# A change to a kernel

A Trainium2 kernel in raw Bass. Each change is traced through the code before it is run; then its result is given, and at the end why.

## The inputs

The reference program's inputs, by name, type and shape:

~~~text
L0_attn_x: float32 [16, 256, 256]
L0_attn_W_in: float32 [9248, 256]
L0_attn_conv_w: float32 [512, 1, 4]
L0_attn_conv_b: float32 [512]
L0_attn_A_log: float32 [32]
L0_attn_D_param: float32 [512]
L0_attn_dt_bias: float32 [32]
L0_attn_W_out: float32 [256, 512]
L0_ffn_gate_w: float32 [8, 256]
L0_ffn_w_up: float32 [704, 256]
L0_ffn_w_gate: float32 [704, 256]
L0_ffn_w_down: float32 [256, 704]
L0_ffn_up_A: float32 [8, 16, 256]
L0_ffn_up_B: float32 [8, 704, 16]
L0_ffn_gate_A: float32 [8, 16, 256]
L0_ffn_gate_B: float32 [8, 704, 16]
L0_ffn_down_A: float32 [8, 16, 704]
L0_ffn_down_B: float32 [8, 256, 16]
~~~

## The kernel

This version passes the check below. Parts that the changes do not touch are left out, as marked.

~~~python
import math
from contextlib import ExitStack
import concourse.bass as bass
from concourse import mybir
F32 = mybir.dt.float32
F32R = mybir.dt.float32r
ACT = mybir.ActivationFunctionType
ALU = mybir.AluOpType
AX_X = mybir.AxisListType.X
P = 128
SEQS, SEQ, DM = 16, 256, 256
TOK = SEQS * SEQ
TILES = TOK // P
KT = DM // P
H, HD, N = 32, 16, 128
DI = H * HD
CT = DI // P
TAPS = 4
GH = 4
GROUPS = H // GH
GCH = GH * HD
PH = 2
PCH = PH * HD
CPS = SEQ // P
BLK = 512
NBLK = TOK // BLK
TPB = BLK // P
E, R = 8, 16
HID = 704
HT = (HID + P - 1) // P
HP = HT * P
FULL = HID // P
LAST = HID - FULL * P
EPS = 1e-5
LORA_ALPHA = 2.0
NEG = -1.0e30
def f32(ap):
    return ap.bitcast(F32)
class Scope:
# ... lines 40 to 42 left out
    def sb(self, name, shape, dt=F32):
        return self.ctx.enter_context(self.nc.sbuf_tensor(f"{self.stage}_{name}", shape, dt))
    def bank(self, name):
        return self.ctx.enter_context(self.nc.psum_tensor(f"{self.stage}_{name}", [P, 512], F32))
    def sem(self, name):
        made = self.nc.alloc_semaphore(f"{self.stage}_{name}")
        self.over.append(made)
        return made
def three_passes(pe, out, wh, wl, xh, xl, start, stop, skip=False):
    pe.matmul(out, wh, xh, start=start, stop=False, skip_group_check=skip)
    pe.matmul(out, wh, xl, start=False, stop=False, skip_group_check=skip)
    return pe.matmul(out, wl, xh, start=False, stop=stop, skip_group_check=skip)
def at_least(eng, sem, value):
    if not isinstance(value, int) or value > 0:
        eng.wait_ge(sem, value)
def finish_moments(v, st, mean, rstd, stats_done, step, var_ready, root_done, rstd_done):
    v.wait_ge(stats_done, TILES)
    v.tensor_tensor(mean[:], st[:, :, 1], st[:, :, 4], ALU.add).then_inc(step, 1)
    v.tensor_tensor(rstd[:], st[:, :, 1], st[:, :, 4], ALU.subtract).then_inc(step, 1)
    v.wait_ge(step, 2)
    v.tensor_scalar(mean[:], mean[:], 0.5, None, ALU.mult).then_inc(step, 1)
    v.scalar_tensor_tensor(rstd[:], rstd[:], 0.25, rstd[:], ALU.mult, ALU.mult).then_inc(step, 1)
    v.tensor_tensor(st[:, :, 0], st[:, :, 2], st[:, :, 5], ALU.add).then_inc(step, 1)
    v.wait_ge(step, 5)
    v.scalar_tensor_tensor(rstd[:], st[:, :, 0], 1.0 / DM, rstd[:], ALU.mult, ALU.add).then_inc(step, 1)
    v.wait_ge(step, 6)
    v.tensor_scalar(rstd[:], rstd[:], EPS, None, ALU.add).then_inc(var_ready, 1)
    v.wait_ge(root_done, 1)
    v.reciprocal(rstd[:], rstd[:]).then_inc(rstd_done, 1)
    v.wait_ge(rstd_done, 1)
def stage_heads(nc, d, keep):
# ... lines 74 to 79 stand in the diff
        VSTEP = 2 * PCH + HD
        LW = SEQ + P
        ncumT = sc.sb("cumT", [P, TILES, H])
# ... lines 83 to 85 left out
        w_h = [sc.sb(f"w_h{j}", [P, KT, 2 * N], F32R) for j in range(GH)]
        w_l = [sc.sb(f"w_l{j}", [P, KT, 2 * N], F32R) for j in range(GH)]
        bc = [sc.sb(f"bc{k}", [P, 2, 2, BLK], F32R) for k in range(2)]
        with ExitStack() as later:
            sl = Scope(nc, later, "hd")
            cum = [sl.sb("cum0", [P, GH, BLK])]
# ... lines 92 to 101 left out
        with ExitStack() as later:
# ... lines 103 to 106 left out
            wgate = Weights(sl, "gate", [
# ... lines 108 to 111 left out
        with ExitStack() as later:
# ... lines 113 to 116 left out
            yst = [sl.sb(f"yst{k}", [PCH, BLK]) for k in range(4)]
# ... lines 118 to 126 left out
        st = sc.sb("st", [P, TILES, 6])
        PAD = TAPS - 1
        vbuf = [sc.sb(f"vbuf{k}", [P, PAD + SEQ]) for k in range(2)]
        shift = sc.sb("shift", [P, TILES])
        taps = sc.sb("taps", [P, CT, TAPS])
        conv_b = sc.sb("conv_b", [P, CT])
# ... lines 133 to 142 stand in the diff
        PB = 2
        x_in = [sc.sem(f"x_in{c}") for c in range(8)]
        stats_done, step, var_ready, root_done, rstd_done, norm_ready = (
            sc.sem(n) for n in ("stats_done", "step", "var_ready", "root_done", "rstd_done", "norm_ready"))
        small_in, pad_ready = sc.sem("small_in"), sc.sem("pad_ready")
        xn0_ready, xn1_ready, tr_done, xhi_done, xlo_done = (
            sc.sem(n) for n in ("xn0_ready", "xn1_ready", "tr_done", "xhi_done", "xlo_done"))
        v_done, acc_done, vbuf_done, dt_done, dt_evac, conv_step, pconv_step, silu_done = (
            sc.sem(n) for n in ("v_done", "acc_done", "vbuf_done", "dt_done", "dt_evac", "conv_step",
                                "pconv_step", "silu_done"))
        vt_done, vtok_c0, vtok_c1 = (sc.sem(n) for n in ("vt_done", "vtok_c0", "vtok_c1"))
        vT_out = [sc.sem(f"vT_out{k}") for k in range(2)]
        vtok_out = [sc.sem(f"vtok_out{k}") for k in range(2)]
        carry_ones, carry_ready, a_exp, na_done = (
            sc.sem(n) for n in ("carry_ones", "carry_ready", "a_exp", "na_done"))
        az_done, ex_done, ln_done, sp_done, ld_done, cum_done, cumtr_done, cumT_done = (
# ... lines 159 to 161 left out
        const_in, zeroed = sc.sem("const_in"), sc.sem("zeroed")
# ... lines 163 to 166 left out
        y_out = [sc.sem(f"y_out{k}") for k in range(4)]
        w_hi, w_lo = sc.sem("w_hi"), sc.sem("w_lo")
        dif_done, msk_done, exp_done, vh_done, vp_done = (
            sc.sem(n) for n in ("dif_done", "msk_done", "exp_done", "vh_done", "vp_done"))
        p_done, bh_done, bl_done, c_done = (sc.sem(n) for n in ("p_done", "bh_done", "bl_done", "c_done"))
        mt_done, mh_done, ml_done, pv_done, ylo_done, yhi_done, y_evac = (
            sc.sem(n) for n in ("mt_done", "mh_done", "ml_done", "pv_done", "ylo_done", "yhi_done", "y_evac"))
# ... lines 174 to 178 left out
        PARTS = (slice(0, CUT), slice(CUT, TILES))
        SLOTS = SEQS + 1
        MIDSLOT = 10
# ... lines 182 to 187 stand in the diff
        def chunk(c):
            return slice(c * W, (c + 1) * W)
        def place(t):
            i = t // GH
            return i, i // NBLK, i % NBLK, t % GH
# ... lines 193 to 197 left out
        def _(sp):
# ... lines 199 to 223 left out
            def load(i):
# ... lines 225 to 234 left out
                for s in range(2):
                    sp.dma_start(vst[k][:, CPS * s:CPS * (s + 1), :],
                                 d["val"][2 * q + s, :, :, g * GCH:(g + 1) * GCH]).then_inc(v_in[k], 16)
            def load_vT(i):
                g, q, k = i // NBLK, i % NBLK, i % 2
                at_least(sp, yhi_done, 2 * (i - 1))
# ... lines 241 to 252 stand in the diff
                             (a_log, "a_log")):
                sp.dma_start(dst[:], d[src]).then_inc(small_in, 16)
            wval.load(sp)
# ... lines 256 to 261 left out
            sp.dma_start(d_param[:], d["d_param"].rearrange("(a c) g -> c a g", c=PCH)).then_inc(const_in, 16)
# ... lines 263 to 295 left out
        def _(pool):
# ... lines 297 to 325 left out
            def diag(k, part):
                row = GH * VSTEP
# ... lines 328 to 372 left out
        def _(pe):
# ... lines 374 to 455 left out
            def value(t, s, c, low):
                i, g, q, j = place(t)
                bank = ps_y[t // PH % 2]
# ... lines 459 to 502 left out
            def values(t):
                i, g, q, j = place(t)
                bank_free(t)
                pe.wait_ge(ml_done, 2 * (t + 1))
                for s in range(2):
                    for c in range(CPS):
# ... lines 509 to 514 stand in the diff
                if t == 0:
                    pe.wait_ge(cumT_done, CPS)
                    project_dt(SEQS - 1)
                if t in (2, 3):
                    transpose_values(SEQS - 4 + t)
                if t in (4, 10, 15):
                    c = (4, 10, 15).index(t) + 1
# ... lines 522 to 531 stand in the diff
                act.wait_ge(var_ready, part + 1)
                act.activation(rstd[:, PARTS[part]], rstd[:, PARTS[part]], ACT.Sqrt).then_inc(root_done, 1)
            def normalise(s):
                t = s * CPS
                act.wait_ge(norm_ready, 1 if t < CUT else 2)
                at_least(act, tr_done, s - 1)
                act.activation(xn[s % 2][:, 0, :], x_sb[:, t, :], ACT.Identity, bias=shift[:, t:t + 1],
                               scale=rstd[:, t:t + 1]).then_inc(xn0_ready, 1)
            def silu(m):
# ... lines 541 to 544 left out
                act.activation(vs[m % 2][:], acc[m % 2][:], ACT.Silu).then_inc(silu_done, 1)
# ... lines 546 to 549 left out
            def step_sizes(n):
                act.wait_ge(dt_done, n + 1)
                rows = slice(H * (n % 2), H * (n % 2 + 1))
# ... lines 553 to 628 left out
            for t in range(UNITS + 1):
                if t < UNITS:
# ... lines 631 to 633 left out
                    act.activation(bc[t % 2][:, 0, 0, :], ps_p[2 * t % PB][:], ACT.Copy).then_inc(bh_done, 1)
# ... lines 635 to 637 left out
                    act.activation(bc[t % 2][:, 0, 1, :], ps_p[(2 * t + 1) % PB][:], ACT.Copy).then_inc(bh_done, 1)
                    if t == 0:
                        step_sizes(SEQS - 1)
                        silu(SEQS - 1)
                        exponential(0)
                    if t in (2, 3):
# ... lines 644 to 649 stand in the diff
                        act.wait_ge(mt_done, 2 * (t - 1) + s + 1)
                        act.activation(m_h[(t - 1) % 2][:, s, :], ps_c[s][:, 0:LW], ACT.Copy).then_inc(mh_done, 1)
# ... lines 652 to 656 left out
                if t == 7:
                    for c in range(2, CH):
                        decay_ln(c)
                if t in (8, 12):
                    decay_scale(t // 4)
# ... lines 662 to 668 stand in the diff
                for t in range(first, end):
                    if t % 4 == 0:
                        v.wait_ge(x_in[t // 4], 16)
                    v.bn_stats(st[:, t, :], x_sb[:, t, :]).then_inc(stats_done, 1)
            def finish_moments(part):
# ... lines 674 to 676 left out
                v.tensor_tensor(m, t[:, :, 1], t[:, :, 4], ALU.add).then_inc(step, 1)
                v.tensor_tensor(r, t[:, :, 1], t[:, :, 4], ALU.subtract).then_inc(step, 1)
                v.wait_ge(step, at + 2)
                v.tensor_scalar(m, m, 0.5, None, ALU.mult).then_inc(step, 1)
                v.scalar_tensor_tensor(r, r, 0.25, r, ALU.mult, ALU.mult).then_inc(step, 1)
                v.tensor_tensor(t[:, :, 0], t[:, :, 2], t[:, :, 5], ALU.add).then_inc(step, 1)
# ... lines 683 to 769 left out
            def evacuate(h):
# ... lines 771 to 774 left out
                v.scalar_tensor_tensor(yst[h % 4][:], vT[i % 2][:, a, :], d_param[:, a, i // NBLK:i // NBLK + 1],
                                       ps_y[h % 2][0:PCH, :], ALU.mult, ALU.add).then_inc(yhi_done, 1)
            v.wait_ge(const_in, 32)
            for t in range(UNITS + 1):
                if t < UNITS:
                    i, g, q, j = place(t)
                    for b in range(2):
                        v.wait_ge(bh_done, 2 * t + b + 1)
                        v.tensor_tensor(bc[t % 2][:, 1, b, :], ps_p[(2 * t + b) % PB][:], f32(bc[t % 2][:, 0, b, :]),
                                        ALU.subtract).then_inc(bl_done, 1)
                    if t in (2, 3):
# ... lines 786 to 791 stand in the diff
                        v.wait_ge(c_done, 2 * (t - 1) + s + 1)
                        v.tensor_tensor(ps_c[s][:, 0:LW], ps_c[s][:, 0:LW], dec[(t - 1) % 3][:, s, :], ALU.mult
# ... lines 794 to 797 left out
                    for s in range(2):
                        v.wait_ge(mh_done, 2 * (t - 1) + s + 1)
                        v.tensor_tensor(m_l[(t - 1) % 2][:, s, :], ps_c[s][:, 0:LW], f32(m_h[(t - 1) % 2][:, s, :]),
                                        ALU.subtract).then_inc(ml_done, 1)
                if t in (0, 7, 11):
                    decay_softplus((0, 7, 11).index(t) + 1)
                if t in (2, 9, 13):
                    decay_scan((2, 9, 13).index(t) + 1)
                if t in (4, 11, 15):
                    decay_rows((4, 11, 15).index(t) + 1, ps_o[0][:, 0:SEQ])
# ... lines 808 to 814 stand in the diff
        self.raws = [sc.sb(f"{name}_{label}", list(hi.shape)) for label, hi, _, _ in items]
        self.loaded = [sc.sem(f"{name}_{label}_loaded") for label, _, _, _ in items]
        self.zeroed, self.hi_done, self.lo_done = (
            sc.sem(f"{name}_{n}") for n in ("zeroed", "hi_done", "lo_done"))
    def zero(self, pool):
        for raw in self.raws:
            pool.memset(raw[:], 0.0).then_inc(self.zeroed, 1)
    def load(self, sp):
        for i, (_, _, _, loads) in enumerate(self.items):
            sp.wait_ge(self.zeroed, i + 1)
            for where, src in loads:
                sp.dma_start(self.raws[i][where], src).then_inc(self.loaded[i], 16)
    def split_hi(self, act, first=0, end=None):
        for i, (_, hi, _, loads) in list(enumerate(self.items))[first:end]:
            act.wait_ge(self.loaded[i], 16 * len(loads))
            act.activation(hi[:], self.raws[i][:], ACT.Copy).then_inc(self.hi_done, 1)
    def split_lo(self, eng):
        for i, (_, hi, lo, _) in enumerate(self.items):
            eng.wait_ge(self.hi_done, i + 1)
            eng.tensor_tensor(lo[:], self.raws[i][:], f32(hi[:]), ALU.subtract).then_inc(self.lo_done, 1)
class StagedWeights:
    def __init__(self, sc, name, items, raws):
        self.items, self.raws = items, raws
        self.names = [label for label, _, _, _ in items]
        self.loaded = [sc.sem(f"{name}_{label}_loaded") for label in self.names]
        self.hi_done, self.lo_done = (sc.sem(f"{name}_{n}") for n in ("hi_done", "lo_done"))
# ... lines 841 to 844 left out
    def split_hi(self, act, label):
        i = self.names.index(label)
        _, hi, _, loads = self.items[i]
        act.wait_ge(self.loaded[i], 16 * len(loads))
        act.activation(hi, self.raws[label], ACT.Copy).then_inc(self.hi_done, 1)
    def split_lo(self, eng, label):
        i = self.names.index(label)
        _, hi, lo, _ = self.items[i]
        eng.wait_ge(self.hi_done, i + 1)
        eng.tensor_tensor(lo, self.raws[label], f32(hi), ALU.subtract).then_inc(self.lo_done, 1)
class Routing:
# ... lines 856 to 868 left out
        self.lg = tile(P, TILES, E)
# ... lines 870 to 879 left out
        self.small_in, self.step, self.top_done, self.hot_done, self.topT_done, self.hotT_done = (
            sc.sem(n) for n in ("small_in", "step", "top_done", "hot_done", "topT_done", "hotT_done"))
# ... lines 882 to 886 left out
    def find(self, v, p, r):
# ... lines 888 to 891 left out
        best, lg, cand, step = self.best_of[:, on], self.lg[:, on, :], self.cand[:, 0:tiles, :], self.step
# ... lines 893 to 910 left out
    def turn(self, pe, p, top_at, hot_at):
        pe.wait_ge(self.top_done, 2 * (p + 1))
        for c in range(CPS):
            last = pe.transpose(top_at[:, c * P:(c + 1) * P], self.top[p][:, c, :, :].rearrange("p r s -> p (r s)"),
                                self.ident)
        last.then_inc(self.topT_done, 1)
        pe.wait_ge(self.hot_done, 2 * (p + 1))
        for i, g in enumerate(self.groups(p)):
            last = pe.transpose(hot_at[:, i * P:(i + 1) * P],
                                self.hot[:, g * 8:(g + 1) * 8, :, :].rearrange("p t r e -> p (t r e)"), self.ident)
        last.then_inc(self.hotT_done, 1)
    def highest(self, v, p, top_at):
        v.wait_ge(self.topT_done, p + 1)
        v.tensor_reduce(self.mx[p], top_at, AX_X, ALU.max).then_inc(self.mx_step, 1)
        v.wait_ge(self.mx_step, p + 1)
        v.tensor_scalar(self.mx[p], self.mx[p], -1.0, None, ALU.mult).then_inc(self.mx_done, 1)
    def soften(self, act, p, top_at, hot_at):
        act.wait_ge(self.mx_done, p + 1)
        act.activation(self.soft[p], top_at, ACT.Exp, bias=self.mx[p], accum_out=self.tot[p]).then_inc(self.soft_exp, 1)
        act.wait_ge(self.hotT_done, p + 1)
# ... lines 931 to 933 left out
    def share(self, v, p):
# ... lines 935 to 937 left out
        v.tensor_scalar(self.soft[p], self.soft[p], self.inv[p], None, ALU.mult).then_inc(self.soft_done, 1)
# ... lines 939 to 951 left out
def stage_back(nc, d, keep, expert_items, routing):
    with ExitStack() as ctx:
        sc = Scope(nc, ctx, "bk")
        xh, xl, wg_h, wg_l = (keep[n] for n in ("xh", "xl", "wg_h", "wg_l"))
        msk0, wbc0 = keep["msk0"], keep["wbc0"]
        ident, rank, lg = routing.ident, routing.rank, routing.lg
# ... lines 958 to 960 left out
        raw_a, raw_b = sc.sb("raw_a", [P, 2048]), sc.sb("raw_b", [P, 1536])
        def two(tile, at, a, b):
# ... lines 963 to 972 left out
        gaps = (raw_b[:, HID:HP], raw_b[:, HP + FULL * P:HP + HID])
# ... lines 974 to 976 left out
        yb = [sc.sb(f"yb{k}", [P, CT, BLK]) for k in range(2)]
        sg = [sc.sb(f"sg{ct}", [P, BLK]) for ct in range(CT)]
        u_h = [sc.sb(f"u_h{k}", [P, CT, BLK], F32R) for k in range(2)]
        u_l = [sc.sb(f"u_l{k}", [P, CT, BLK], F32R) for k in range(2)]
        x_sb = [sc.sb(f"x{k}", [P, TPB, DM]) for k in range(2)]
        xn = sc.sb("xn", [P, TPB, DM])
# ... lines 983 to 997 stand in the diff
        var_ready, root_done, rstd_done, xn_ready, tr_done, hi_done, lo_done = (
            sc.sem(n) for n in ("var_ready", "root_done", "rstd_done", "xn_ready", "tr_done", "hi_done", "lo_done"))
        l_done, lT_done, lt_done, lg_done, zeroed, first_in = (
            sc.sem(n) for n in ("l_done", "lT_done", "lt_done", "lg_done", "zeroed", "first_in"))
        LASTSTEP = NBLK + 3
        block = ctx.enter_context(nc.Block())
        def live(n):
            return 0 <= n < NBLK
        def place(m):
# ... lines 1007 to 1029 stand in the diff
            sp.dma_start(ident, d["ident"]).then_inc(routing.small_in, 16)
# ... lines 1031 to 1037 stand in the diff
                    m = s - 2
                    sp.wait_ge(x_done, 2 * (m + 1))
                    sp.dma_start(d["x1"][:, m * TPB:(m + 1) * TPB, :], x_sb[m % 2][:]).then_inc(x1_out[m % 2], 16)
                    if live(s):
                        load_x(s)
                if s in LOADS:
                    labels, last, count = LOADS[s]
                    sp.wait_ge(last.lo_done, count)
                    for label in labels:
                        expert_w.load(sp, label)
                if 0 < s - 3 < NBLK:
                    m = s - 3
                    sp.wait_ge(hi_done, m + 1)
                    sp.dma_start(d["x2h"][m], f32(x2h[place(m)][:])).then_inc(x2_out[(m - 1) % 2], 16)
# ... lines 1052 to 1055 left out
                if s == 8:
                    sp.wait_ge(routing.out, routing.stored(0))
                    for r in range(2):
                        sp.dma_start(msk0[:, r, :], d["hot"][r * E:(r + 1) * E, 0:BLK].unsqueeze(1)
                                     .broadcast_to([E, R, BLK])).then_inc(first_in, 16)
                    sp.dma_start(wbc0[:], d["soft"][:, 0:BLK].partition_broadcast(P)).then_inc(first_in, 16)
            sp.wait_ge(first_in, 48)
            for k in range(2):
                sp.wait_ge(x1_out[k], 16 * (NBLK // 2))
                sp.wait_ge(x2_out[k], 32 * ((NBLK - k) // 2))
        @block.tensor
        def _(pe):
# ... lines 1068 to 1074 stand in the diff
                                            kt == 0, kt == KT - 1)
                    last.then_inc(g_done, 1)
            def project_out(m):
# ... lines 1078 to 1083 stand in the diff
                    for q in (2 * b, 2 * b + 1):
                        tok = slice(q * P, (q + 1) * P)
                        for ct in range(CT):
                            last = three_passes(pe, ps_o[b][:, (q % 2) * DM:(q % 2 + 1) * DM],
                                                u_h[k][:, ct, tok], u_l[k][:, ct, tok],
                                                wo_h[:, ct, :], wo_l[:, ct, :], ct == 0, ct == CT - 1)
                    last.then_inc(o_done, 1)
            def turn(m):
                if m == 0:
                    pe.wait_ge(routing.small_in, 32)
                pe.wait_ge(xn_ready, m + 1)
                at_least(pe, lo_done, m)
                for kt in range(KT):
                    for q in range(TPB):
                        last = pe.transpose(ps_t[kt][:, q * P:(q + 1) * P], xn[:, q, kt * P:(kt + 1) * P], ident)
                last.then_inc(tr_done, 1)
            def logits(m):
                if m == 0:
                    pe.wait_ge(route_w.lo_done, 1)
                pe.wait_ge(lo_done, m + 1)
# ... lines 1104 to 1108 left out
                last.then_inc(l_done, 1)
            def turn_logits(m):
                pe.wait_ge(lT_done, m + 1)
                at_least(pe, lg_done, m)
                if m == 3:
                    pe.wait_ge(routing.soft_exp, 1)
                    pe.wait_ge(routing.hot_copied, 1)
                for q in range(TPB):
# ... lines 1117 to 1154 stand in the diff
                        act.wait_ge(u_done, CT * s + ct + 1)
                        act.activation(u_h[s % 2][:, ct, :], yb[s % 2][:, ct, :], ACT.Copy).then_inc(uh_done, 1)
                if s == 1:
# ... lines 1158 to 1163 stand in the diff
                if live(s - 2):
                    m = s - 2
                    act.wait_ge(tr_done, m + 1)
                    at_least(act, l_done, m - 1)
                    if m > 0:
                        at_least(act, x2_out[(m - 1) % 2], 32 * ((m - 1) // 2))
                    for kt in range(KT):
                        last = act.activation(x2h[place(m)][:, kt, :], ps_t[kt][:], ACT.Copy)
                    last.then_inc(hi_done, 1)
                if s >= NBLK:
                    for label in SPLITS.get(s, ()):
                        expert_w.split_hi(act, label)
        @block.gpsimd
        def _(pool):
            for part in (raw_b[:, 0:KT * P], *gaps):
                pool.memset(part, 0.0).then_inc(zeroed, 1)
# ... lines 1180 to 1187 stand in the diff
                    expert_w.split_lo(pool, label)
        @block.vector
        def _(v):
            def low(s, ct):
                v.wait_ge(uh_done, CT * s + ct + 1)
                v.tensor_tensor(u_l[s % 2][:, ct, :], yb[s % 2][:, ct, :], f32(u_h[s % 2][:, ct, :]), ALU.subtract
                                ).then_inc(ul_done, 1)
            def normalise(m):
                k = m % 2
                v.wait_ge(root_done, m + 1)
                v.reciprocal(rstd[k][:], rstd[k][:]).then_inc(rstd_done, 1)
# ... lines 1199 to 1204 left out
            def residual(m):
                k = m % 2
                v.wait_ge(x_in[k], 16 * (m // 2 + 1))
                for b in range(2):
                    v.wait_ge(o_done, 2 * m + b + 1)
                    two = x_sb[k][:, 2 * b:2 * b + 2, :]
                    v.tensor_tensor(two, ps_o[b][:].rearrange("p (q d) -> p q d", q=2), two, ALU.add).then_inc(x_done, 1)
# ... lines 1212 to 1240 stand in the diff
                if live(s - 2):
                    normalise(s - 2)
                if live(s):
# ... lines 1244 to 1248 left out
                    routing.highest(v, 0, top_at)
                if live(s - 1):
                    residual(s - 1)
# ... lines 1252 to 1260 stand in the diff
EXPERT_WEIGHTS = (("bu", [HP], 1, 0), ("bg", [HP], 1, 768), ("au", [KT, P], 0, 0), ("ag", [KT, P], 0, 256),
                  ("wu", [KT, HP], 0, 512), ("wg", [KT, FULL * P], 1, 1536), ("da", [HT, P], 1, 2816),
                  ("wd", [HT, DM], 0, 2048), ("db", [DM], 1, 3584))
def expert_weights(xh, xl, d):
    w = {}
    for name, shape, half, at in EXPERT_WEIGHTS:
        for part, place in (("h", xh), ("l", xl)):
# ... lines 1268 to 1288 left out
def stage_experts(nc, d, w, keep, routing):
    with ExitStack() as ctx:
        sc = Scope(nc, ctx, "ffn")
# ... lines 1292 to 1295 left out
        x2h = [keep["x2h0"], sc.sb("x2h1", [P, KT, BLK], F32R)]
        x2l = [keep["x2l0"], sc.sb("x2l1", [P, KT, BLK], F32R)]
# ... lines 1298 to 1307 left out
        mix_f = [sc.sb(f"mix_f{j}", [P, BLK]) for j in range(4)]
        mix_h, mix_l = (sc.sb(n, [P, HT, BLK], F32R) for n in ("mix_h", "mix_l"))
        z_f = [keep["late"][:, r * BLK:(r + 1) * BLK] for r in range(2)]
# ... lines 1311 to 1318 stand in the diff
            [sc.sem(f"{n}{k}") for k in range(2)] for n in ("x2_in", "msk_in", "w_in", "x1_in", "out_done"))
        ax_done, mdif_done, amf_done, amh_done, aml_done = (
            sc.sem(n) for n in ("ax_done", "mdif_done", "amf_done", "amh_done", "aml_done"))
        ug0_done, ug1_done, s0_done, s1_done, p0_done, p1_done = (
            sc.sem(n) for n in ("ug0_done", "ug1_done", "s0_done", "s1_done", "p0_done", "p1_done"))
        chf_done, chh_done, chl_done, mixf_done, mixh_done, mixl_done, da_done = (
            sc.sem(n) for n in ("chf_done", "chh_done", "chl_done", "mixf_done", "mixh_done", "mixl_done",
                                "da_done"))
        zp_done, zf_done, zh_done, zl_done, fin_done, fin_evac = (
            sc.sem(n) for n in ("zp_done", "zf_done", "zh_done", "zl_done", "fin_done", "fin_evac"))
# ... lines 1329 to 1334 left out
        def gate_of(h):
            h %= HT
            return ps_g[h % 2][LAST:2 * LAST, :] if h == FULL else ps_g[h % 2][:]
        def up_of(h):
            h %= HT
# ... lines 1340 to 1350 stand in the diff
                for h in range(HT):
                    step(n, h, k)
            for n in range(2):
# ... lines 1354 to 1359 left out
        def live(n, end):
            return not isinstance(n, int) or 0 <= n < end
# ... lines 1362 to 1403 left out
        def _(pe):
            def a_x(n, k):
                at_least(pe, x2_in[k], 16 * (n + k))
                for b, (w_h, w_l) in enumerate(((au_h, au_l), (ag_h, ag_l))):
                    at_least(pe, fin_evac, 2 * (n - 2) + b + 1)
                    at_least(pe, amf_done, 4 * n)
                    for kt in range(KT):
# ... lines 1411 to 1427 stand in the diff
                if h == 5 and live(n + 1, NBLK):
                    a_x(n + 1, 1 - k)
                hid = slice(h * P, (h + 1) * P)
                if live(c, STEPS):
# ... lines 1432 to 1441 left out
                    for out, w_h, w_l, b_h, b_l, a, read in () if h == FULL else (
# ... lines 1443 to 1445 left out
                        for kt in range(KT):
                            three_passes(pe, out[:], w_h[:, kt, hid], w_l[:, kt, hid],
                                         x2h[k][:, kt, :], x2l[k][:, kt, :], kt == 0, False)
                        pe.wait_ge(aml_done, 4 * n + a + 1)
# ... lines 1450 to 1459 stand in the diff
                    prev = slice(hh * P, (hh + 1) * P)
                    pe.wait_ge(p0_done, c)
                    pe.wait_ge(aml_done, 4 * (nn + 1))
                    up = ps_g[hh % 2] if hh == FULL else ps_u[hh % 2]
# ... lines 1464 to 1561 left out
        def _(v):
# ... lines 1563 to 1574 left out
            def step(n, h, k):
# ... lines 1576 to 1606 left out
                if h == 4 and live(n - 1, NBLK):
                    m, kk = n - 1, 1 - k
                    v.wait_ge(x1_in[kk], 8 * (m - kk) + 16)
                    for b in range(2):
                        v.wait_ge(fin_done, 2 * m + b + 1)
                        two = xo[kk][:, 2 * b:2 * b + 2, :]
# ... lines 1613 to 1619 left out
                if live(c - 4, STEPS):
# ... lines 1621 to 1624 left out
                    v.tensor_tensor(low[at, hh, :], mix_f[mix_slot(h, k)][on], f32(mix_h[on, hh, :]), ALU.subtract
                                    ).then_inc(mixl_done, 1)
# ... lines 1627 to 1635 left out
def program(nc, d):
    before = len(Scope.over)
    with ExitStack() as whole:
        sm = Scope(nc, whole, "m")
# ... lines 1640 to 1645 stand in the diff
            stage_heads(nc, d, keep)
        nc.clear_and_free_semaphores(Scope.over[before:])
        nc.all_engine_barrier()
        keep.update(x2h0=sm.sb("x2h0", [P, KT, BLK], F32R), x2l0=sm.sb("x2l0", [P, KT, BLK], F32R),
# ... lines 1650 to 1654 left out
def kernel(**inputs):
# ... lines 1656 to 1663 left out
    arrays = {
# ... lines 1665 to 1686 left out
        "rank": np.ascontiguousarray(np.broadcast_to(np.arange(E, 0, -1, dtype=np.float32), (P, E))),
        "mask": np.where(np.arange(P)[None, :] >= np.arange(P)[:, None], 0.0, NEG).astype(np.float32),
    }
    nc = bacc.Bacc("TRN2", target_bir_lowering=False, num_devices=1)
# ... lines 1691 to 1697 stand in the diff
    d["out"] = nc.dram_tensor("out", [SEQS, SEQ, DM], F32, kind="ExternalOutput").ap()
    program(nc, d)
    r = run_bass_kernel_spmd(nc, [arrays], core_ids=[0])
    return r.results[0]["out"]
~~~

## The check

Each version is built for the chip and then run in the instruction-level simulator with its race detector on. The run must end, and the outputs must be finite and agree with the reference within bounds. A version can fail by a data race, a semaphore race, a deadlock, NaN or inf, wrong values, a read of memory that it has not written, or a refusal by the build. The simulator fills memory that was never written with NaN and refuses most reads of bytes that still belong to an earlier tile.

## Change 1, to the kernel above

~~~diff
--- before.py
+++ after.py
@@ -74,6 +74,7 @@
     with ExitStack() as ctx:
         sc = Scope(nc, ctx, "hd")
         mean, rstd, xh, xl = (keep[n] for n in ("mean", "rstd", "xh", "xl"))
+        wg_h, wg_l = keep["wg_h"], keep["wg_l"]
         CH = 4
         RING = 6
         W = TOK // 2 // CH
@@ -133,10 +134,9 @@
         dt_bias = sc.sb("dt_bias", [2 * H, 1])
         a_log, na = sc.sb("a_log", [2 * H, 1]), sc.sb("na", [2 * H, 1])
         d_param = sc.sb("d_param", [PCH, GH // PH, GROUPS])
-        ps_t = sc.bank("ps_t")
-        ps_v = [[sc.bank(f"ps_v{k}{b}") for b in range(2)] for k in range(2)]
+        ps_o, ps_t = keep["banks"][0:2], keep["banks"][2]
+        ps_v = [[keep["banks"][3], sc.bank("ps_v01")], [sc.bank("ps_v10"), sc.bank("ps_v11")]]
         ps_dt = sc.bank("ps_dt")
-        ps_o = [sc.bank(f"ps_o{k}") for k in range(2)]
         ps_p = [ps_t, ps_v[0][0]]
         ps_c = [ps_v[0][1], ps_dt]
         ps_y = [ps_v[1][0], ps_v[1][1]]
@@ -182,6 +182,7 @@
         ITERS = GROUPS * NBLK
         UNITS = GH * ITERS
         HALVES = UNITS // PH
+        SPLIT_GATE = (UNITS - 15, UNITS - 13)
         block = ctx.enter_context(nc.Block())
         def live(n):
             return 0 <= n < SEQS
@@ -241,12 +242,12 @@
                 sp.dma_start(vT[k][:], d["vT"][g * GCH:(g + 1) * GCH, q * BLK:(q + 1) * BLK]
                              .rearrange("(a c) l -> c a l", c=PCH)).then_inc(vT_in[k], 16)
             def store(i):
-                first = i // NBLK * SEQS + 2 * (i % NBLK)
+                g, q = i // NBLK, i % NBLK
                 for a in range(GH // PH):
                     h = 2 * i + a
                     sp.wait_ge(y_evac, h + 1)
-                    sp.dma_start(d["y"][first:first + 2, a * PCH:(a + 1) * PCH, :].rearrange("s c l -> c s l"),
-                                 yst[h % 4][:].rearrange("c (s l) -> c s l", s=2)).then_inc(y_out[h % 4], 16)
+                    row = g % 2 * GCH + a * PCH
+                    sp.dma_start(d["y"][q, row:row + PCH, g // 2, :], yst[h % 4][:]).then_inc(y_out[h % 4], 16)
             for c in range(2):
                 load_x(c)
             for dst, src in ((ident, "ident"), (taps, "taps"), (conv_b, "conv_b"), (dt_bias, "dt_bias"),
@@ -509,6 +510,16 @@
                         value(t, s, c, False)
                         last = value(t, s, c, True)
                 last.then_inc(pv_done, 1)
+            def first_gate(ct):
+                if ct == 0:
+                    pe.wait_ge(wgate.lo_done, KT)
+                    pe.wait_ge(cumT_done, CPS * CH)
+                if ct == 2:
+                    pe.wait_ge(bl_done, 2 * UNITS)
+                bank = keep["banks"][ct]
+                for kt in range(KT):
+                    three_passes(pe, bank[:], wg_h[:, kt, ct * P:(ct + 1) * P], wg_l[:, kt, ct * P:(ct + 1) * P],
+                                 xh[:, kt, 0:BLK], xl[:, kt, 0:BLK], kt == 0, kt == KT - 1)
             for t in range(UNITS + 3):
                 if t < UNITS:
                     project(t)
@@ -522,10 +533,17 @@
                     pe.wait_ge(vtok_c0, SEQS)
                     pe.wait_ge(cumT_done, CPS * c)
                     transpose_cum(c, ps_o[0])
+                if t == UNITS:
+                    first_gate(0)
                 if 1 <= t <= UNITS:
                     scores_and_values(t - 1, t - 3 if t >= 3 else None)
+                if t == UNITS:
+                    first_gate(1)
                 if t > UNITS:
                     values(t - 3)
+                if t == UNITS + 1:
+                    first_gate(2)
+            first_gate(3)
         @block.scalar
         def _(act):
             def root(part):
@@ -644,6 +662,10 @@
                         copy_rows(SEQS - 4 + t)
                     if g + 1 < GROUPS and to_split(q, j) is not None:
                         split_weights(g + 1, to_split(q, j))
+                    if t in SPLIT_GATE:
+                        kt = SPLIT_GATE.index(t)
+                        act.wait_ge(wgate.loaded[0], 16)
+                        act.activation(wg_h[:, kt, :], wgate.raws[0][:, kt, :], ACT.Copy).then_inc(wgate.hi_done, 1)
                 if t >= 1:
                     at_least(act, pv_done, t - 2)
                     for s in range(2):
@@ -662,7 +684,6 @@
                 if t % PH == 0 and t >= 4:
                     copy_low(t // PH - 2)
             copy_low(HALVES - 1)
-            wgate.split_hi(act)
         @block.vector
         def _(v):
             def moments(first, end):
@@ -786,6 +807,11 @@
                         copy_rows(SEQS - 4 + t)
                     if g + 1 < GROUPS and to_split(q, j) is not None:
                         split_weights(g + 1, to_split(q, j))
+                    if t in SPLIT_GATE:
+                        kt = SPLIT_GATE.index(t)
+                        v.wait_ge(wgate.hi_done, kt + 1)
+                        v.tensor_tensor(wg_l[:, kt, :], wgate.raws[0][:, kt, :], f32(wg_h[:, kt, :]), ALU.subtract
+                                        ).then_inc(wgate.lo_done, 1)
                 if t >= 1:
                     v.wait_ge(exp_done, t)
                     for s in range(2):
@@ -808,7 +834,6 @@
                 if t in (3, 5):
                     decay_abs((t + 1) // 2)
             evacuate(HALVES - 1)
-            wgate.split_lo(v)
 class Weights:
     def __init__(self, sc, name, items):
         self.items = items
@@ -983,15 +1008,17 @@
         x2h = [keep["x2h0"]] + [sc.sb(f"x2h{k}", [P, KT, BLK], F32R) for k in range(2)]
         x2l = [keep["x2l0"]] + [sc.sb(f"x2l{k}", [P, KT, BLK], F32R) for k in range(2)]
         lgT = sc.sb("lgT", [P, BLK])
+        idle = sc.sb("idle", [P, 1])
         st = [sc.sb(f"st{k}", [P, TPB, 6]) for k in range(2)]
         mean, rstd = ([sc.sb(f"{n}{k}", [P, TPB]) for k in range(2)] for n in ("mean", "rstd"))
-        ps_g = [sc.bank(f"ps_g{k}") for k in range(2)]
-        ps_o = [sc.bank(f"ps_o{b}") for b in range(2)]
+        first_gate = keep["banks"]
+        ps_g, ps_o = first_gate[0:2], first_gate[2:4]
         ps_t = [sc.bank(f"ps_t{kt}") for kt in range(KT)]
         ps_l, ps_lt = sc.bank("ps_l"), sc.bank("ps_lt")
         top_at = ps_lt[0:4 * routing.PARTS[0][1], 0:SEQ]
         hot_at = ps_lt[:, SEQ:SEQ + P]
-        y_in, x_in, x1_out, x2_out = ([sc.sem(f"{n}{k}") for k in range(2)] for n in ("y_in", "x_in", "x1_out", "x2_out"))
+        x_in, x1_out, x2_out = ([sc.sem(f"{n}{k}") for k in range(2)] for n in ("x_in", "x1_out", "x2_out"))
+        y_in = [[sc.sem(f"y_in{k}{half}") for half in range(2)] for k in range(2)]
         g_done, sg_done, u_done, uh_done, ul_done, o_done, x_done, stats_done, moment_step = (
             sc.sem(n) for n in ("g_done", "sg_done", "u_done", "uh_done", "ul_done", "o_done", "x_done",
                                 "stats_done", "moment_step"))
@@ -1007,23 +1034,19 @@
             return 0 if m == 0 else 1 + (m - 1) % 2
         @block.sync
         def _(sp):
-            y_view = d["y"].rearrange("(c f s) r l -> f r c s l", c=CT, f=2)
             x_view = d["x"].rearrange("s (c p) d -> p (s c) d", p=P)
-            def load_y(n):
-                k = n % 2
+            def load_y(n, half):
                 at_least(sp, ul_done, CT * (n - 1))
-                for half in range(2):
-                    rows = slice(half * GCH, (half + 1) * GCH)
-                    for ct in range(CT):
-                        sp.dma_start(yb[k][rows, ct, :].rearrange("p (s l) -> p s l", l=SEQ),
-                                     y_view[half, :, ct, n * 2:n * 2 + 2, :]).then_inc(y_in[k], 16)
+                two = slice(2 * half, 2 * half + 2)
+                sp.dma_start(yb[n % 2][:, two, :], d["y"][n, :, two, :]).then_inc(y_in[n % 2][half], 16)
             def load_x(n):
                 k = n % 2
                 at_least(sp, xn_ready, n - 1)
                 at_least(sp, x1_out[k], 16 * (n // 2))
                 sp.dma_start(x_sb[k][:], x_view[:, n * TPB:(n + 1) * TPB, :]).then_inc(x_in[k], 16)
-            load_y(0)
+            load_y(0, 0)
             out_w.load(sp, "out")
+            load_y(0, 1)
             load_x(0)
             sp.wait_ge(zeroed, 3)
             route_w.load(sp, "route")
@@ -1031,7 +1054,8 @@
             sp.dma_start(rank, d["rank"]).then_inc(routing.small_in, 16)
             for s in range(LASTSTEP):
                 if live(s + 1):
-                    load_y(s + 1)
+                    for half in range(2):
+                        load_y(s + 1, half)
                 if s == 0:
                     load_x(1)
                 if live(s - 2):
@@ -1068,7 +1092,7 @@
             def gate(n):
                 cols = slice(n * BLK, (n + 1) * BLK)
                 for ct in range(CT):
-                    at_least(pe, sg_done, CT * n + ct - 1)
+                    pe.wait_ge(sg_done, ct + 1 if n == 1 and ct < 2 else CT * n + ct - 1)
                     for kt in range(KT):
                         last = three_passes(pe, ps_g[ct % 2][:], wg_h[:, kt, ct * P:(ct + 1) * P],
                                             wg_l[:, kt, ct * P:(ct + 1) * P], xh[:, kt, cols], xl[:, kt, cols],
@@ -1078,6 +1102,7 @@
                 k = m % 2
                 if m == 0:
                     pe.wait_ge(out_w.lo_done, 1)
+                    pe.wait_ge(sg_done, CT)
                 pe.wait_ge(ul_done, CT * (m + 1))
                 for b in range(2):
                     at_least(pe, x_done, 2 * (m - 1) + b + 1)
@@ -1117,38 +1142,36 @@
                     last = pe.transpose(ps_lt[:, q * P:(q + 1) * P], lgT[:, q * P:(q + 1) * P], ident)
                 last.then_inc(lt_done, 1)
             for s in range(LASTSTEP):
-                if live(s):
+                if 0 < s < NBLK:
                     gate(s)
                 if s == 6:
                     pe.wait_ge(lg_done, 3)
                     routing.turn(pe, 0, top_at, hot_at)
-                if s < NBLK and live(s - 3):
+                if s >= NBLK and live(s - 3):
                     logits(s - 3)
                 if live(s - 1):
                     project_out(s - 1)
-                if s >= NBLK:
+                if s < NBLK and live(s - 3):
                     logits(s - 3)
+                if s < NBLK and live(s - 2):
+                    turn(s - 2)
                 if live(s - 3):
                     turn_logits(s - 3)
-                if live(s - 2):
+                if s >= NBLK and live(s - 2):
                     turn(s - 2)
         @block.scalar
         def _(act):
             for s in range(LASTSTEP):
                 if live(s):
                     for ct in range(CT):
-                        act.wait_ge(g_done, CT * s + ct + 1)
+                        at_least(act, g_done, CT * (s - 1) + ct + 1)
                         at_least(act, u_done, CT * (s - 1) + ct + 1)
-                        act.activation(sg[ct][:], ps_g[ct % 2][:], ACT.Silu).then_inc(sg_done, 1)
+                        act.activation(sg[ct][:], (ps_g[ct % 2] if s else first_gate[ct])[:], ACT.Silu).then_inc(sg_done, 1)
                 if s == 0:
                     out_w.split_hi(act, "out")
                 if live(s - 2):
                     act.wait_ge(var_ready, s - 1)
                     act.activation(rstd[s % 2][:], rstd[s % 2][:], ACT.Sqrt).then_inc(root_done, 1)
-                if live(s - 3):
-                    act.wait_ge(l_done, s - 2)
-                    at_least(act, lt_done, s - 3)
-                    act.activation(lgT[:], ps_l[:], ACT.Copy).then_inc(lT_done, 1)
                 if live(s):
                     at_least(act, o_done, 2 * (s - 1))
                     for ct in range(CT):
@@ -1158,6 +1181,12 @@
                     route_w.split_hi(act, "route")
                 if s == 6:
                     routing.soften(act, 0, top_at, hot_at)
+                if live(s - 3):
+                    act.wait_ge(l_done, s - 2)
+                    at_least(act, lt_done, s - 3)
+                    act.activation(lgT[:], ps_l[:], ACT.Copy).then_inc(lT_done, 1)
+                if live(s - 2) and live(s + 1):
+                    act.activation(idle[:], idle[:], ACT.Silu)
                 if s < NBLK:
                     for label in SPLITS.get(s, ()):
                         expert_w.split_hi(act, label)
@@ -1180,8 +1209,8 @@
             for s in range(LASTSTEP):
                 if live(s):
                     k = s % 2
-                    pool.wait_ge(y_in[k], 128 * (s // 2 + 1))
                     for ct in range(CT):
+                        pool.wait_ge(y_in[k][ct // 2], 16 * (s // 2 + 1))
                         pool.wait_ge(sg_done, CT * s + ct + 1)
                         pool.tensor_tensor(yb[k][:, ct, :], yb[k][:, ct, :], sg[ct][:], ALU.mult).then_inc(u_done, 1)
                 for label in SPLITS.get(s, ()):
@@ -1212,29 +1241,35 @@
                     for q in range(2 * b, 2 * b + 2):
                         v.wait_ge(x_done, 2 * m + b + 1)
                         v.bn_stats(st[k][:, q, :], x_sb[k][:, q, :]).then_inc(stats_done, 1)
+            def moments(m):
+                k = m % 2
+                sums, dif, var = st[k][:, :, 0], st[k][:, :, 3], rstd[k][:]
                 v.wait_ge(stats_done, TPB * (m + 1))
-                v.tensor_tensor(mean[k][:], st[k][:, :, 1], st[k][:, :, 4], ALU.add).then_inc(moment_step, 1)
-                v.tensor_tensor(rstd[k][:], st[k][:, :, 1], st[k][:, :, 4], ALU.subtract).then_inc(moment_step, 1)
-                v.wait_ge(moment_step, 6 * m + 2)
-                v.tensor_scalar(mean[k][:], mean[k][:], 0.5, None, ALU.mult).then_inc(moment_step, 1)
-                v.scalar_tensor_tensor(rstd[k][:], rstd[k][:], 0.25, rstd[k][:], ALU.mult, ALU.mult
+                v.tensor_tensor(sums, st[k][:, :, 1], st[k][:, :, 4], ALU.add).then_inc(moment_step, 1)
+                v.tensor_tensor(dif, st[k][:, :, 1], st[k][:, :, 4], ALU.subtract).then_inc(moment_step, 1)
+                v.scalar_tensor_tensor(var, st[k][:, :, 2], EPS * DM, st[k][:, :, 5], ALU.add, ALU.add
                                        ).then_inc(moment_step, 1)
-                v.tensor_tensor(st[k][:, :, 0], st[k][:, :, 2], st[k][:, :, 5], ALU.add).then_inc(moment_step, 1)
-                v.wait_ge(moment_step, 6 * m + 5)
-                v.scalar_tensor_tensor(rstd[k][:], st[k][:, :, 0], 1.0 / DM, rstd[k][:], ALU.mult, ALU.add
-                                       ).then_inc(moment_step, 1)
-                v.wait_ge(moment_step, 6 * m + 6)
-                v.tensor_scalar(rstd[k][:], rstd[k][:], EPS, None, ALU.add).then_inc(var_ready, 1)
+                v.wait_ge(moment_step, 5 * m + 2)
+                v.scalar_tensor_tensor(dif, dif, 0.25, dif, ALU.mult, ALU.mult).then_inc(moment_step, 1)
+                v.tensor_scalar(mean[k][:], sums, 0.5, None, ALU.mult).then_inc(moment_step, 1)
+                v.wait_ge(moment_step, 5 * m + 5)
+                v.scalar_tensor_tensor(var, var, 1.0 / DM, dif, ALU.mult, ALU.add).then_inc(var_ready, 1)
+            def split_low(m):
+                v.wait_ge(hi_done, m + 1)
+                for kt in range(KT):
+                    last = v.tensor_tensor(x2l[place(m)][:, kt, :], ps_t[kt][:], f32(x2h[place(m)][:, kt, :]), ALU.subtract)
+                last.then_inc(lo_done, 1)
+            def copy_logits(m):
+                v.wait_ge(lt_done, m + 1)
+                v.tensor_copy(lg[:, m * TPB:(m + 1) * TPB, :],
+                              ps_lt[:].rearrange("p (q e) -> p q e", q=TPB)[:, :, 0:E]).then_inc(lg_done, 1)
             for s in range(LASTSTEP):
                 if s == 0:
                     out_w.split_lo(v, "out")
                 if live(s - 3):
-                    m = s - 3
-                    v.wait_ge(hi_done, m + 1)
-                    for kt in range(KT):
-                        last = v.tensor_tensor(x2l[place(m)][:, kt, :], ps_t[kt][:], f32(x2h[place(m)][:, kt, :]),
-                                               ALU.subtract)
-                    last.then_inc(lo_done, 1)
+                    split_low(s - 3)
+                if live(s - 2):
+                    moments(s - 2)
                 if live(s):
                     low(s, 0)
                     low(s, 1)
@@ -1252,9 +1287,7 @@
                 if s == 6:
                     routing.share(v, 0)
                 if live(s - 3):
-                    v.wait_ge(lt_done, s - 2)
-                    v.tensor_copy(lg[:, (s - 3) * TPB:(s - 2) * TPB, :],
-                                  ps_lt[:].rearrange("p (q e) -> p q e", q=TPB)[:, :, 0:E]).then_inc(lg_done, 1)
+                    copy_logits(s - 3)
                 if s in (4, 5):
                     v.wait_ge(lg_done, 2)
                     routing.find(v, 0, s - 4)
@@ -1311,8 +1344,7 @@
         z_h, z_l = sc.sb("z_h", [P, BLK], F32R), sc.sb("z_l", [P, BLK], F32R)
         ps_u = [sc.bank(f"ps_u{j}") for j in range(2)]
         ps_g = [sc.bank(f"ps_g{j}") for j in range(2)]
-        ps_d = [sc.bank(f"ps_d{r}") for r in range(2)]
-        ps_a = [sc.bank(f"ps_a{b}") for b in range(2)]
+        ps_d, ps_a = keep["banks"][0:2], keep["banks"][2:4]
         top_at = ps_d[0][0:4 * (NBLK - routing.PARTS[1][0]), 0:SEQ]
         hot_at = ps_d[1][:, 0:len(routing.groups(1)) * P]
         x2_in, msk_in, w_in, x1_in, out_done = (
@@ -1340,11 +1372,12 @@
             return ps_g[h % 2][0:LAST, :] if h == FULL else ps_u[h % 2][:]
         def low_of(hi, lo, h):
             return (hi, slice(LAST, 2 * LAST)) if h % HT == FULL else (lo, slice(0, P))
-        def down_passes(pe, out, hi, lo, w_h, w_l, h, start, stop, swap):
+        def down_passes(pe, out, hi, lo, w_h, w_l, h, start, stop, swap, skip=False):
             terms = [(hi, w_h), (hi, w_l)] if h == FULL else [(hi, w_h), (lo, w_h), (hi, w_l)]
             for m, (x, w) in enumerate(terms):
                 a, b = (x, w) if swap else (w, x)
-                last = pe.matmul(out, a, b, start=start and m == 0, stop=stop and m == len(terms) - 1)
+                last = pe.matmul(out, a, b, start=start and m == 0, stop=stop and m == len(terms) - 1,
+                                 skip_group_check=skip)
             return last
         def walk(eng, step):
             def blocks(n, k):
@@ -1411,17 +1444,23 @@
                         last = three_passes(pe, ps_a[b][:], w_h[:, kt, :], w_l[:, kt, :],
                                             x2h[k][:, kt, :], x2l[k][:, kt, :], kt == 0, kt == KT - 1)
                     last.then_inc(ax_done, 1)
-            def output(n, k):
-                pe.wait_ge(mixl_done, HT * (n + 1))
+            def output(n, hidden):
+                for h in hidden:
+                    if h == 0:
+                        pe.wait_ge(amf_done, 4 * NBLK if isinstance(n, int) and n == NBLK - 1 else 4 * (n + 2))
+                        at_least(pe, fin_evac, 2 * n)
+                    pe.wait_ge(mixl_done, HT * n + h + 1)
+                    for q in range(TPB):
+                        tok = slice(q * P, (q + 1) * P)
+                        down_passes(pe, ps_a[q // 2][:, (q % 2) * DM:(q % 2 + 1) * DM], mix_h[:, h, tok], mix_l[:, h, tok],
+                                    wd_h[:, h, :], wd_l[:, h, :], h, h == 0 and q % 2 == 0, False, True, True)
+            def output_last(n):
                 pe.wait_ge(zl_done, n + 1)
                 for b in range(2):
                     for q in (2 * b, 2 * b + 1):
                         tok = slice(q * P, (q + 1) * P)
-                        out = ps_a[b][:, (q % 2) * DM:(q % 2 + 1) * DM]
-                        for h in range(HT):
-                            down_passes(pe, out, mix_h[:, h, tok], mix_l[:, h, tok],
-                                        wd_h[:, h, :], wd_l[:, h, :], h, h == 0, False, True)
-                        last = three_passes(pe, out, z_h[:, tok], z_l[:, tok], db_h[:], db_l[:], False, True)
+                        last = three_passes(pe, ps_a[b][:, (q % 2) * DM:(q % 2 + 1) * DM], z_h[:, tok], z_l[:, tok],
+                                            db_h[:], db_l[:], False, q % 2 == 1, True)
                     last.then_inc(fin_done, 1)
             def step(n, h, k):
                 c = n * HT + h
@@ -1450,10 +1489,10 @@
                         last = three_passes(pe, out[:], b_h[:, hid], b_l[:, hid],
                                             am_h[k][:, a, :], am_l[k][:, a, :], False, True)
                     last.then_inc(ug0_done, 1)
-                if h == 4 and live(n - 1, NBLK):
-                    if live(n, NBLK):
-                        pe.wait_ge(amf_done, 4 * (n + 1))
-                    output(n - 1, 1 - k)
+                if live(n - 1, NBLK):
+                    output(n - 1, {1: (0, 1), 2: (2, 3), 3: (4,), 4: (5,)}.get(h, ()))
+                    if h == 4:
+                        output_last(n - 1)
                 if live(c - 1, STEPS):
                     hh = (h - 1) % HT
                     nn, kk = (n, k) if h >= 1 else (n - 1, 1 - k)
@@ -1640,6 +1679,7 @@
         keep = {"xh": sm.sb("xh", [P, KT, TOK], F32R), "xl": sm.sb("xl", [P, KT, TOK], F32R)}
         for n in ("wg_h", "wg_l"):
             keep[n] = sm.sb(n, [P, KT, DI], F32R)
+        keep["banks"] = [sm.bank(f"bank{b}") for b in range(4)]
         with ExitStack() as ctx:
             sc = Scope(nc, ctx, "k")
             keep.update(mean=sc.sb("mean", [P, TILES]), rstd=sc.sb("rstd", [P, TILES]))
@@ -1691,7 +1731,7 @@
     d = {n: nc.dram_tensor(n, v.shape, mybir.dt.from_np(v.dtype), kind="ExternalInput").ap()
          for n, v in arrays.items()}
     for n, shape, dt in (("vT", [DI, TOK], F32), ("val", [SEQS, P, CPS, DI], F32),
-                         ("cum", [H, TOK], F32), ("y", [GROUPS * SEQS, GCH, SEQ], F32), ("x1", [P, TILES, DM], F32),
+                         ("cum", [H, TOK], F32), ("y", [NBLK, P, CT, BLK], F32), ("x1", [P, TILES, DM], F32),
                          ("x2h", [NBLK, P, KT, BLK], F32), ("x2l", [NBLK, P, KT, BLK], F32),
                          ("hot", [2 * E, TOK], F32), ("soft", [2, TOK], F32)):
         d[n] = nc.dram_tensor(f"{n}_scratch", shape, dt, kind="Internal").ap()
~~~

### Trace

1. Hunks in diff order.
 - Heads: `wg_h, wg_l` are taken from `keep`. PSUM banks 0..3 move to `keep["banks"]`, so `ps_o` is 0 and 1, `ps_t` is 2 and `ps_v[0][0]` is 3.
 - `SPLIT_GATE` is added. `store` writes a new `y` layout.
 - PE gains `first_gate(0..3)`. The gate split moves from the end of Scalar and Vector into steps 241 and 243.
 - Back: new tile `idle`, shared banks, and `y_in` per slot and half. `load_y` is halved and `gate(0)` is dropped.
 - Back: PE order changes, the Scalar `lgT` copy moves, and an `idle` Silu is added. The moments are rewritten with 5 steps each.
 - Experts: `ps_d, ps_a` are shared, and `output` is spread over h = 1..4 with one start per bank.
 - Program: 4 banks are allocated. `y` becomes [8, 128, 4, 512].

2. PSUM count. Heads has 4 + `ps_v01`, `ps_v10`, `ps_v11` + `ps_dt` = 8. Back has 4 + 2 `ps_t` + `ps_l` + `ps_lt` = 8. Experts has 4 + 2 + 2 = 8. All fit the 8 banks.

3. `y` addressing. For channel 64g + 32a + c, the column tile is g // 2 and the row is (g % 2)·64 + 32a + c, which is `row = g % 2 * GCH + a * PCH`. Block q is the leading index. `load_y` reads `d["y"][n, :, two, :]`, shape [128, 2, 512], into the same shape of `yb`. The layouts agree.

4. Gate split. ITERS = 8·8 = 64 and UNITS = 256, so the steps are 241 and 243, both inside `if t < UNITS`. Scalar increments `hi_done` to 1 and 2, Vector waits `kt + 1`, and `lo_done` reaches 2 = KT. PE at t = 256 waits for 2; by then it has issued scores up to 254, so Vector at 243 does not need a later PE instruction. The load of `wgate` and its raw buffer's neighbours are left out.

5. Does `first_gate` overwrite a bank still being read? Bank 0 held the cumulative transposes; `pe.wait_ge(cumT_done, CPS * CH)` waits for 8. Banks 2 and 3 are `ps_p`; `pe.wait_ge(bl_done, 2 * UNITS)` waits for 512, the last subtraction that reads them. Bank 1's printed uses are not visible. Each bank's group opens at kt 0 and stops at kt 1.

6. These matmuls signal no semaphore, and Scalar reads the banks at s = 0 with `at_least(act, g_done, CT * (s - 1) + ct + 1)`, at most 0, so no wait. The stage hand-over is `nc.clear_and_free_semaphores(...)` and `nc.all_engine_barrier()`, which stands between the writes and the reads.

7. Back gate counts. For n = 1, ct 0 and 1 wait for `sg_done` 1 and 2, the reads of banks 0 and 1. For ct = 2 the wait is 5, the read of the new bank 0; n = 2, ct = 0 waits for 7, the read of (1, 2). `project_out(0)` waits for CT = 4, freeing banks 2 and 3. Scalar's `g_done` wait at s = 1 starts at 1, as PE now counts from n = 1.

8. Order at s = 3. PE: `gate(3)`, `project_out(2)`, `logits(0)`, `turn(1)`, `turn_logits(0)`. Vector first runs `split_low(0)`, needing `hi_done` 1 from Scalar's s = 2, then `moments(1)` needing 8 `stats_done` from the previous step's residual. Scalar's root precedes its `u_h` work, then `lgT` waits for `l_done` 1 and the hi copy for `tr_done` 2. No cycle. At s = 6, `soften` precedes `lgT`, while `turn_logits(3)` waits for both afterwards. At s = 8, `turn_logits(5)` precedes `turn(6)`, matching Scalar's `lgT` before hi. At s = 10 only `logits(7)` and its turn remain.

9. Moments. Steps 1..5 are sums, dif, var, squared dif and mean; the waits 5m + 2 and 5m + 5 precede the reads. The result (M2a + EPS·DM + M2b)/DM + 0.25·dif² is variance plus EPS. Column 3 is overwritten only after `stats_done` and is not read as a count again.

10. `y_in`: each of four semaphores gets 16 per use, and the pool waits `16 * (s // 2 + 1)`. Reuse of `yb` is held by `ul_done` CT·(n − 1). That is correct.

11. Experts. At block n, h = 1, `output(n − 1, (0, 1))` waits for `amf_done` 4(n + 1), or 32 at the last, so the `a_x(n)` data in `ps_a` has been consumed. The h waits on `mixl_done` follow a Vector lag of four steps, so chunk 5 is ready at Vector step h = 3, before PE needs it at h = 4. `a_x(n + 1)` at h = 5 still waits for `fin_evac`.

12. Two column groups share a bank. The start is only at h = 0, q even, first pass. The Trainium skill's PSUM page says that a start clears the bits of the whole bank, so the odd q's first matmul overwrites its disjoint columns and later ones add. This is the permitted idiom.

13. The new name `idle`. It is made by `idle = sc.sb("idle", [P, 1])`. Its sole use in the diff is `act.activation(idle[:], idle[:], ACT.Silu)`, first reached at s = 2 (`live(0) and live(3)`), and last at s = 6. Which instruction writes it before s = 2? The printed pool memsets cover `raw_b` and `gaps` only. As the name is new, no unchanged left-out line can write it. The activation therefore reads its input 128 × 4 bytes before any write under that name. The first write is that activation's own output.

14. Could ordering or stale bytes save it? The bytes either were never written and hold NaN, or hold what a heads-stage tensor left there. The check names both as unallowed reads. The result reaches no output, so wrong values do not follow from it. Later `idle` reads are ordered after the earlier write: the `u_done` waits at step s follow `sg_done` increments that Scalar issues after the previous `idle`, and the Trainium skill states strict FIFO for that engine.

15. Forecast: the semaphore counts, bank reuse and accumulation starts close. The fault that remains is the Silu on `idle` at s = 2, a read of a tile that nothing wrote, met on every schedule. The doubt is whether bytes left finite by the heads stage let it run unnoticed.

Verdict before the run: it reads memory that it has not written, or goes out of bounds (chance of passing: 29 in 100).

### Result

The version read memory that it had not written, or went out of bounds.

~~~text
RuntimeError: Attempt to read data for sbuf tensor bk_idle (id: 111) accessed memory that's uninitialized
~~~

## Trying a fix

Step 13 found this fault: `bk_idle` in the message is the tile of `idle = sc.sb("idle", [P, 1])`. A repair that keeps this Silu on `idle` must write the tile before the Silu at s = 2; a fourth Pool memset counted on `zeroed`, awaited by Scalar, supplies both value and order.

~~~diff
--- before.py
+++ after.py
@@ -1187,4 +1187,5 @@
                     act.activation(lgT[:], ps_l[:], ACT.Copy).then_inc(lT_done, 1)
                 if live(s - 2) and live(s + 1):
+                    act.wait_ge(zeroed, 4)
                     act.activation(idle[:], idle[:], ACT.Silu)
                 if s < NBLK:
@@ -1205,5 +1206,5 @@
         @block.gpsimd
         def _(pool):
-            for part in (raw_b[:, 0:KT * P], *gaps):
+            for part in (raw_b[:, 0:KT * P], *gaps, idle[:]):
                 pool.memset(part, 0.0).then_inc(zeroed, 1)
             for s in range(LASTSTEP):
~~~

The memset fills all 128 × 1 elements, and Scalar's wait for 4 orders it before the first Silu, whose result stays 0. `sp.wait_ge(zeroed, 3)` still counts the same three memsets, since the new one follows them on Pool. No tile or semaphore is added. The remaining risk is a left-out line that counts `zeroed` differently, or a second fault later in the stages that the read of `idle` hid. Chance of passing: 85 in 100.

The patched version failed with a data race.

~~~text
PsumBankConflict: PSUM bank conflict (core 0): DVE READ(bk_ps_lt) and the earlier PE WRITE(bk_ps_lt) both use PSUM bank 7, partitions 0-31, and nothing orders them: the earlier instruction is PE instruction #9353 and engine DVE is only synchronized with PE instructions through #9352. Two engines may not access one 2048-byte PSUM bank within the same 32-partition quadrant at the same time, reads included and whether or not their bytes overlap (here partitions 0-127 on PE and 0-7 on DVE): the bank is one single-ported RAM per partition and the hardware does not arbitrate. On trn2 the NEFF runs to completion and NRT reports TRAINIUM_NC_ERROR_TYPE_PSUM_COLLISION (NRT_EXEC_COMPLETED_WITH_ERR, code 1004), a colliding read can return corrupted data and a colliding Activation or DVE write is mostly dropped; measured for every pairing of a PE write, an Activation read or write and a DVE read or write in one block, clean across quadrants and across banks. Order the two with a semaphore wait, or put them on different banks. (neuron-cc's scheduler fences such pairs, in a pass concourse does not 
~~~

### A second try, on top of the first

The run shows the read of `idle` gone; a conflict that it hid now appears. DVE's read of partitions 0-7 is likely `highest` on `top_at`; it waits only for `topT_done`, the increment on PE #9352. PE #9353 is likely the first transpose into `hot_at`, in the same bank `ps_lt`. The old Scalar order waited at s = 6 for `l_done` 4, issued after both groups of transposes, before `u_h`; `uh_done` carried that order to Vector's `low`, likely before `highest`. Moving the `lgT` copy below `soften` cut that path. Vector therefore needs `hotT_done` 1 before `highest`. Scalar's read in `soften` follows through `mx_done`. The expert stage places `top_at` and `hot_at` in separate banks, so the wait belongs at this call, and the moved copy can stay.

~~~diff
--- before.py
+++ after.py
@@ -1283,4 +1283,5 @@
                     route_w.split_lo(v, "route")
                 if s == 6:
+                    v.wait_ge(routing.hotT_done, 1)
                     routing.highest(v, 0, top_at)
                 if live(s - 1):
~~~

`hotT_done` rises on the last hot transpose, so both transpose groups are complete before Vector reads the bank; `turn_logits(3)` still waits for `soft_exp`. PE reaches `turn` without needing `highest`, and the old path already imposed this order, so a cycle is unlikely. The new risk is a wait that left-out lines of `find` make late, or another order that the moved `lgT` copy carried. Later stages of the change also remain unproven by a run. Chance of passing: 80 in 100.

The patched version passed the check.

The pass confirms that the memset with its wait and the wait for `hotT_done` together suffice. The wait for `hotT_done` supplies a missing order and cures the second fault. The memset gives `idle` a written value; it only quiets the check, as no output depends on that value. Change 1 stays whole. `highest` can no longer overlap the hot transposes, an overlap that the old order excluded too. The second try calls the reader and its place likely; the printed lines bear both out, since `highest` reads `top_at` after a wait for `topT_done` alone, and its call follows `low(s, 0)` and `low(s, 1)`. That no left-out line adds a wait for the hot transposes follows from the message. The second hunk was not tested alone, and the patched version was not run on a chip.

## Why change 1 failed

For `idle`, the rule that unwritten memory may as a rule not be read comes from the check and the message. Nothing protected the line before change 1, since neither the tile nor the Silu existed. The wait of `sp` for 3 can stay: the fourth increment comes after the three that it counts, in Pool's order.

The second fault falls under the Trainium skill's PSUM page: two engines may not access one bank and 32-partition quadrant at the same time, reads included, even at disjoint bytes. `topT_done` covers only the first group of transposes, while `hot_at` shares the bank with `top_at`. Before change 1 the early `lgT` copy protected the read by a detour over Scalar and Vector's own `low`; `highest` never had a wait of its own for the second group.

On a chip the unwritten input would do no harm to the output: in the code nothing but this Silu reads `idle`. Only the checker objects. This was not run on a chip.

The trace in hindsight. The forecast of the first failure was right, and step 13, which holds, decided it. The recount agrees: the Silu runs at s = 2 to 6, the split steps are 241 and 243, and the bank totals are 8 in each stage. The result settles the doubt in step 15 about stale bytes. Its claim that bank reuse closes did not hold: step 8 followed the moved `lgT` copy for cycles, but not for the orders that the copy had carried, and the first run stopped before that fault. Steps 4 and 5 rested partly on left-out lines and said so. The patched version ran to the end, so its pass also covers the later stages.

To carry over. When a change adds a scratch tile used in place by a filler instruction, look for the write that precedes its first read, even if its result is unused. When a change moves an instruction past others on its engine, list the orders that its waits passed on to other engines, and check without them each pair of accesses by two engines that may have rested on them. In one PSUM bank and quadrant such a pair needs an order even at disjoint bytes and for reads.
